# A change to a kernel

A Trainium2 kernel in raw Bass. Each change is traced through the code before it is run; then its result is given, and at the end why.

## The inputs

The reference program's inputs, by name, type and shape:

~~~text
x: float32 [32, 64, 256]
cond_1024: float32 [32, 256]
L0_cond_Wx: float32 [256, 1024]
L0_cond_Wh: float32 [256, 1024]
L0_cond_b: float32 [1024]
L0_ffn_k0: bool [512, 1024]
L0_ffn_k1: bool [1024, 1024]
L0_ffn_k2: bool [1024, 256]
L0_ffn_s0: float32 []
L0_ffn_s1: float32 []
L0_ffn_s2: float32 []
~~~

## The kernel

This version passes the check below. Parts that the changes do not touch are left out, as marked.

~~~python
import concourse.bass as bass
from concourse import mybir
from contextlib import ExitStack
from itertools import accumulate
import math
F32 = mybir.dt.float32
F32R = mybir.dt.float32r
F16 = mybir.dt.float16
F8 = mybir.dt.float8e5
I32 = mybir.dt.int32
U32 = mybir.dt.uint32
U8 = mybir.dt.uint8
ALU = mybir.AluOpType
ACT = mybir.ActivationFunctionType
AX = mybir.AxisListType
P = 128
B = 32
T = 64
NJ = 8
NWK = 4
WARM = 16
HS = 1024.0
S0 = 2.0 ** -7
S1 = 2.0 ** -6
SIGNS = 0x80808080
ONE1 = 0x24242424
ONE2 = 0x3C3C3C3C
GROUPS = ((0, 4), (4, 8))
FLAT = "p a b c -> p (a b c)"
CHUNKS = ((0, 8), (8, 8), (16, 8), (24, 8), (32, 8), (40, 12), (52, 12))
N1, N2 = 5, 6
NW = B * CHUNKS[N1][1]
X_BANKS = (6, 7, 4, 5, 0, 1, 2, 3)
WX_GROUPS = ((0, 1, 0, 2), (0, 1, 2, 4), (1, 2, 0, 2), (1, 2, 2, 4), (0, 2, 4, 6), (0, 2, 6, 8))
X2_STEPS = (1, 2)
X3_STEPS = (4, 5)
W0_STEPS = (0, 3, 6)
W1_STEPS = (7, 8)
W2_STEPS = (15,)
AHEAD_O = 6
MIX_STEP, MIXES = 10, 32
CHORES, EVICTIONS = 1.3, 1.7
STEP, CHAIN, CHAIN_MIN, LOW, AHEAD, KEEP = 0.87, 2.46, 2.87, 0.33, 0.30, 0.05
def fill(t):
    return 3.4 if t < 0 else 1.8 if t < 1 else 2.3 if t < 9 else 2.2 if t < 16 else 2.3
class Seen:
    def __init__(self, eng):
        self.eng = eng
        self.past = {}
    def wait_ge(self, sem, value):
        if self.past.get(sem.name, 0) < value:
            self.past[sem.name] = value
            self.eng.wait_ge(sem, value)
def matmuls(tile):
    return {"x": 6, 0: 4, 1: 16, "o": 4, "p1": 8, "p2": 8, "p3": 8, "p4": 8, "p5": 8, "p6": 8, "p7": 8}[tile[0]]
def width(tile):
    if tile[0] == "x":
        return 512
    return NW if str(tile[0])[0] == "p" else B * CHUNKS[tile[1]][1]
def cost(tile):
    return 0.229 if tile[0] == "x" else 0.000422 * width(tile)
def vector_cost(tile):
    return 0.05 + 0.0011 * width(tile)
def act_cost(tile):
    return 0.48 if tile[0] == "y" else 0.67 if tile[0] == "x" else 0.95 if tile[:2] == (0, N1) else 0.38
def pool_cost(chore):
    return {"mix": 0.65, "y": 0.74, 0: 0.93}[chore[0]]
def tile_order():
    def third(c, m):
        at = (2, 2, 3, 4, 5, 6, 6, 7) if c == 0 else (0, 1, 2, 3, 4, 5, 6, 6) if c < N1 - 1 else (1, 2, 3, 4, 5, 6, 6, 7)
        return [((0, c + 1, n), 4) for n in range(8) if at[n] == m]
    at_o = (5, 5, 6, 6, 7, 7)
    order = [(("x", i, j), 6) for i in (1, 2) for j in range(NJ)]
    for m in range(8):
        order += [(("x", 3, n), 6) for n in range(NJ) if (0, 1, 2, 3, 4, 5, 6, 8)[n] == m] + [((0, 0, m), 4)]
    order.append((("x", 3, 7), 6))
    for c in range(N1):
        for m in range(8):
# ... lines 79 to 87 left out
    def products(q, *ms):
        return [(("p" + str(q), m), a) for m in ms for a in range(8)]
    def outs(c, *ks):
        return [(("o", c, k), a) for k in ks for a in range(4)]
    others = outs(N1 - 1, *range(8))
    order = left + others[:10]
# ... lines 94 to 102 left out
def make_plan():
    pe, act, dve, pool = ([[] for _ in range(T + 2)] for _ in range(4))
    bank, before = {}, {}
# ... lines 106 to 110 left out
    chores = []
    ahead = 0.0
    def ready(tile, a, t):
        if tile[0] == "x":
            inputs = t >= (-1, -1, 3, 6)[tile[1]]
        elif tile[0] == 0:
            inputs = t >= sum(CHUNKS[tile[1]])
        elif tile[0] == 1:
            inputs = (0, tile[1], a // 2) in emptied
        elif tile[0] == "p1":
            inputs = (0, N1, a // 2) in paired
        elif tile[0] == "p2":
            inputs = (0, N1, 4 + a // 2) in paired and ("p1", tile[1]) in emptied
        else:
            inputs = (1, tile[1], tile[2]) in emptied
            first = tile[1] > 0 and tile[2] == 0 and a == 0
            inputs = inputs and (not first or all(("y", tile[1] - 1, mo) in emptied for mo in range(2)))
        return inputs and (before.get(tile) is None or before[tile] in emptied)
    def place(tile):
        if tile[0] in ("x", 0, 1, "p1", "p3", "p4", "p5") and tile not in bank:
            bank[tile], before[tile] = free.pop(0)
        elif tile[0] in ("p2", "p6", "p7") and tile not in bank:
            old = ({"p2": "p1", "p6": "p5", "p7": "p6"}[tile[0]], tile[1])
            bank[tile], before[tile] = bank[old], old
    order, done, piece, credit = tile_order(), {}, 0, 0.0
    left = order[0][1]
    for t in range(-1, T):
        credit = min(credit, 1.0) + fill(t)
        finished, spent = [], 0.0
# ... lines 140 to 165 left out
                finished.append((tile, spent))
            elif tile[2] == 7:
                finished += [(("y", tile[1], mo), spent) for mo in range(2)]
        if 0 <= t and any(tile[0] == "x" for tile, _ in pe[t]):
            pe[t].sort(key=lambda p: p[0][0] == "x")
            ends = list(accumulate(cost(tile) for tile, _ in pe[t]))
            finished = [(tile, at) for (tile, a), at in zip(pe[t], ends) if a + 1 == matmuls(tile)]
        late, held = [], []
        if MIX_STEP <= t < MIX_STEP + MIXES:
            chores.append(("mix", t - MIX_STEP))
        chores.sort(key=lambda x: (x[0] != 0, x[0] == "mix"))
        while chores and 0 <= t < T and sum(map(pool_cost, pool[t] + chores[:1])) <= CHORES:
            pool[t].append(chores.pop(0))
        paired.update(pool[t])
        for tile, at in sorted(kept + finished, key=lambda x: x[0][0] == "y"):
# ... lines 181 to 192 left out
        if t == T - 1:
            now = list(todo)
        else:
            time = ahead + STEP + spent - CHAIN - KEEP - LOW * (t in W2_STEPS)
            now = []
            for x in todo:
                if len(now) < 2 or sum(map(vector_cost, now + [x])) <= time:
# ... lines 200 to 210 left out
        order[piece] = (order[piece][0], left)
    for tile, n in order[piece:]:
        for _ in range(n):
# ... lines 214 to 218 left out
        free.sort(key=lambda b: empty_at[b[1]])
# ... lines 220 to 233 left out
def lstm_ffn(nc, x_d, small_d, wx_d, wh_d, k0_d, k1_d, k2_d, out_d):
    ctx = ExitStack()
    with ctx:
        def sb(name, shape, dt):
            return ctx.enter_context(nc.sbuf_tensor(name, shape, dt))
        def pb(name):
            return ctx.enter_context(nc.psum_tensor(name, [P, 512], F32))
        def sem(name):
            return ctx.enter_context(nc.semaphore("s_" + name))
        x = sb("x", [P, 2, T * B], F32)
        xs = sb("xs", [P, 2, 2, 2, 512], F32R)
# ... lines 245 to 247 left out
        biasS = sb("biasS", [P, NJ], F32)
        sc = sb("sc", [P, 16], F32)
        mx = sb("mx", [P, 8], F32)
        max2 = sb("max2", [P, 2], F32)
        sci = sb("sci", [P, 10], I32)
        hz = sb("hz", [P, 2, 2, B], F16)
        k0 = sb("k0", [P, 2, 512], U32)
        k1 = sb("k1", [P, 8 * 256], U32)
        k2 = sb("k2", [P, 8 * 64], U32)
# ... lines 257 to 259 left out
        h1 = sb("h1", [P, 2, 16 * NW], F16)
# ... lines 261 to 272 left out
        mix = sb("mix", [P, 4, 4, 512], F8)
# ... lines 274 to 276 left out
        bias, sv = small[:, 2 * B:2 * B + NJ], small[:, 2 * B + NJ:2 * B + NJ + 3]
        wx = xw[:, 12:14]
# ... lines 279 to 284 left out
        def cut(flat, first, *shape):
            part = flat[:, first:first + math.prod(shape)]
            names = ["a", "b", "c", "d"][:len(shape)]
            return part.rearrange(f"p ({' '.join(names)}) -> p {' '.join(names)}", **dict(zip(names, shape)))
# ... lines 289 to 301 left out
        c22, c21 = cut(h2flat, 0, 4, 2, NW), cut(h2flat, 8 * NW, 4, 2, NW)
        a11, a21, a12, a22 = (w1[:, 4 * j:4 * j + 4, 512 * i:512 * i + 512] for j in range(2) for i in range(2))
        h1s = [cut(h1[:, c % 2], 0, 8, 2, B * CHUNKS[c][1]) for c in range(N1)] + [b1]
        G = [pb("G0"), pb("G1")]
        ACC = [pb("ACC0"), pb("ACC1")]
        WK = [pb(f"WK{i}") for i in range(NWK)]
        TILE = WK + ACC + G
        scale2, scale = (sci[:, n:n + 1].bitcast(F32) for n in (2, 3))
        scale_h0, half_x0, half_gain0 = (sci[:, n:n + 1].bitcast(F32) for n in (7, 8, 9))
        FAC = sc[:, 15:16]
        dwh = [sem(f"dwh{g}") for g in range(4)]
        dwx = [sem(f"dwx{g}") for g in range(len(WX_GROUPS))]
        dx0 = [sem(f"dx0_{k}") for k in range(2)]
        dx = [sem(f"dx{i}") for i in range(1, 4)]
        dsmall, dk0, dk1, dk2 = (sem(n) for n in ("dsmall", "dk0", "dk1", "dk2"))
        dy = [sem(f"dy{mo}") for mo in range(2)]
        wxh, wxl, whi, wlo, xh, xl = (sem(n) for n in ("wxh", "wxl", "whi", "wlo", "xh", "xl"))
        xh0, xh1 = sem("xh0"), sem("xh1")
        zeroed, maxed, max_all, scaled, biased, signed, hz_hi, hz_lo = (
            sem(n) for n in ("zeroed", "maxed", "max_all", "scaled", "biased", "signed", "hz_hi", "hz_lo"))
        w0_made, w1_made, w2_made = (sem(n) for n in ("w0_made", "w1_made", "w2_made"))
# ... lines 323 to 325 left out
        x_mm, x_out, o_mm = sem("x_mm"), sem("x_out"), sem("o_mm")
# ... lines 327 to 335 left out
        pe_plan, act_plan, dve_plan, pool_plan, bank, before = make_plan()
        def layer_dst(tile, part):
            return h1s[tile[1]][:, tile[2], part] if tile[0] == 0 else h2[:, tile[2], part, 0:width(tile)]
        def layer_src(tile):
            return TILE[bank[tile]][:, 0:width(tile)]
        def term(i, k):
            return (t1f, t23[:, 0], t23[:, 1], t4f)[i][:, k]
        def steps_of(c):
            return slice(B * CHUNKS[c][0], B * sum(CHUNKS[c]))
        def out_sum(c, mo):
            return TILE[bank["y", mo]] if c == N2 else ACC[mo]
# ... lines 347 to 349 left out
        def wait_x_out(e, tile):
            e.wait_ge(x_out, NJ * tile[1] + tile[2] + 1)
        def wait_x_hi(e, i, k):
            if i == 0 and k == 0:
                e.wait_ge(xh0, 1)
            elif i == 1:
                e.wait_ge(xh1, k + 1)
            else:
                e.wait_ge(xh, 2 * max(i - 1, 0) + k)
        def wx_group(k, j):
            return next(n for n, (k0, k1, j0, j1) in enumerate(WX_GROUPS) if k0 <= k < k1 and j0 <= j < j1)
        def wx_part(v, g):
            k0, k1, j0, j1 = WX_GROUPS[g]
            return v[:, k0:k1, j0:j1].rearrange("p k j c -> p k (j c)")
# ... lines 364 to 367 left out
            def load_wx(g):
                eng.dma_start(wx_part(wx, g), wx_part(wx_d, g)).then_inc(dwx[g], 16)
# ... lines 370 to 394 left out
        def _(eng):
            e = Seen(eng)
            def step(t):
# ... lines 398 to 414 left out
                for g, (j0, j1) in enumerate(GROUPS):
                    for j in range(j0, j1):
                        for k in range(2):
                            ins = eng.matmul(G[g][:, 64 * (j - j0):64 * (j - j0 + 1)], w16[:, 0, j, k],
                                             pair[:, k].rearrange("p a b -> p (a b)"),
                                             start=False, stop=j == j1 - 1 and k == 1, skip_group_check=True)
                    ins.then_inc(gates[g])
            def x_matmul(tile, a):
                _, i, j = tile
# ... lines 424 to 426 left out
                    k, wp, xp = ((0, 0, 0), (1, 0, 0), (0, 0, 1), (1, 0, 1), (0, 1, 0), (1, 1, 0))[a]
                else:
                    k, wp, xp = ((0, 0, 0), (0, 1, 0), (1, 0, 0), (1, 1, 0), (0, 0, 1), (1, 0, 1))[a]
                if wp:
                    e.wait_ge(wxl, wx_group(k, j) + 1)
                else:
                    e.wait_ge(wxh, wx_group(k, j) + 1)
                if xp:
                    e.wait_ge(xl, 2 * i + k + 1)
                else:
                    wait_x_hi(e, i, k)
                ins = eng.matmul(TILE[bank[tile]][:, :], wxs[:, wp, k, j], xs[:, i % 2, xp, k], start=a == 0, stop=a == 5)
                if a == 5:
                    ins.then_inc(x_mm)
            def layer_matmul(tile, a):
                layer, c, m = tile
# ... lines 443 to 447 left out
                    w, rhs = w0[:, k, 128 * m:128 * m + 128], h16[:, s0:s0 + n, k, part]
                else:
                    e.wait_ge(lo_made[0], 8 * c + k + 1)
                    e.wait_ge(w1_made, 2)
                    w, rhs = w1[:, k, 128 * m:128 * m + 128], h1s[c][:, k, part]
                last = a == matmuls(tile) - 1
                ins = eng.matmul(layer_src(tile), w, rhs, start=a == 0, stop=last)
                if last:
                    ins.then_inc(n2_mm if c == N2 else l_mm[layer])
            def product_matmul(tile, a):
                q, m = int(tile[0][1]), tile[1]
                k, part = a // 2, a % 2
                if q < 3:
                    e.wait_ge(r1_lo, 4 * (q - 1) + k + 1)
                    e.wait_ge(w1_made, 2)
                elif q == 3:
                    e.wait_ge(mixed, MIXES)
                    e.wait_ge(lo22, k + 1)
                else:
# ... lines 467 to 525 left out
            def matmul(tile, a):
                if a == 0 and tile[0] != "o":
                    wait_empty(before[tile])
                if tile[0] == "x":
                    x_matmul(tile, a)
                elif tile[0] == "o" and tile[1] >= N1:
                    last_out_matmul(tile, a)
                elif tile[0] == "o":
                    out_matmul(tile, a)
                elif tile[0] in (0, 1):
                    layer_matmul(tile, a)
                else:
                    product_matmul(tile, a)
# ... lines 539 to 555 left out
        def _(eng):
            e = Seen(eng)
            def wx_hi(g):
                e.wait_ge(dwx[g], 16)
                eng.activation(wx_part(wxs[:, 0], g), wx_part(wx, g), ACT.Copy).then_inc(wxh)
            def w_hi(g):
                e.wait_ge(scaled, 3 if g == 0 else 2)
                eng.activation(w16[:, 0, 2 * g:2 * g + 2].rearrange(FLAT), wh[:, 2 * g:2 * g + 2].rearrange(FLAT),
                               ACT.Copy, scale=scale2 if g == 0 else scale).then_inc(whi)
            def x_hi(i, k):
                if i == 0:
                    e.wait_ge(dx0[k], 16)
                else:
                    e.wait_ge(dx[i - 1], 16)
                    e.wait_ge(x_mm, NJ * (i - 1))
                eng.activation(xs[:, i % 2, 0, k, :], x[:, k, 512 * i:512 * i + 512], ACT.Copy).then_inc(xh)
            def x_empty(tile):
                _, i, j = tile
                e.wait_ge(x_mm, NJ * i + j + 1)
                e.wait_ge(biased, 2)
                if i == 3:
                    e.wait_ge(wxl, len(WX_GROUPS))
                    e.wait_ge(wlo, 4)
                eng.activation(xw[:, 4 * i:4 * i + 4, j], TILE[bank[tile]][:, :].rearrange("p (u c) -> p u c", c=128),
                               ACT.Identity, bias=biasS[:, j:j + 1], scale=2.0 if j < 2 else 1.0).then_inc(x_out)
            def seed(t, g):
                if t % 16 == 0:
                    wait_x_out(e, ("x", t // 16, 3 if t == 0 and g == 0 else 7))
                src = xw[:, t // 4, 4 * g:4 * g + 4].rearrange("p j (t b) -> p j t b", t=4)[:, :, t % 4]
                eng.activation(G[g][:, 0:256].rearrange("p (j h b) -> p j h b", h=2, b=B),
                               src.unsqueeze(2).broadcast_to((P, 4, 2, B)), ACT.Copy,
                               scale=half_x0 if t == 0 else half_x).then_inc(seeded[g])
            def layer_hi(tile):
                layer, c, m = tile
                e.wait_ge(l_mm[layer], 8 * c + m + 1)
                if layer == 0 and 2 <= c < N1:
                    e.wait_ge(l_mm[1], 8 * (c - 1))
                if layer == 0 and c == N1:
                    e.wait_ge(seeded[1], 32)
                    eng.activation(r1[:, m], layer_src(tile), ACT.Relu).then_inc(r1_made)
                if layer == 1 and c > 0:
                    if m < 7:
                        e.wait_ge(o_mm, 7 * (c - 1) + m + 1)
                    else:
                        e.wait_ge(acc_mm[1], c)
                eng.activation(layer_dst(tile, 0), layer_src(tile), ACT.Relu).then_inc(hi_made[layer])
            def p1_copy(tile):
                e.wait_ge(prod_mm[1], tile[1] + 1)
                e.wait_ge(seeded[1], 32)
                eng.activation(p1s[:, tile[1]], layer_src(tile), ACT.Copy).then_inc(p1_made)
            def c11_hi(tile):
                e.wait_ge(prod_mm[2], tile[1] + 1)
                e.wait_ge(l_mm[1], 8 * (N1 - 1))
                eng.activation(c11[:, tile[1], 0], layer_src(tile), ACT.Relu).then_inc(c_hi[11])
            def empty(tile):
                if tile[0] == "x":
                    x_empty(tile)
                elif tile[0] == "p1":
                    p1_copy(tile)
                elif tile[0] == "y":
                    y_copy(tile)
                elif tile[0] == "p2":
                    c11_hi(tile)
                else:
                    layer_hi(tile)
            def y_copy(tile):
                _, c, mo = tile
                e.wait_ge(acc_mm[mo], c + 1)
                e.wait_ge(signed, 6)
                e.wait_ge(y_made[mo], c)
                eng.activation(ty[:, mo], ACC[mo][:, 0:width(tile)], ACT.Copy, scale=FAC).then_inc(y_out[mo])
            def n2_relu(k):
                e.wait_ge(n2_mm, 2 * k + 1)
                e.wait_ge(seeded[1], T)
                if k >= 2:
                    e.wait_ge(t_made[2], k - 1)
                eng.activation(r12[:, k % 2], layer_src((0, N2, k)), ACT.Relu).then_inc(r12_made)
            def n2_hi(k):
                e.wait_ge(n2_mm, 2 * k + 2)
                eng.activation(b22[:, k, 0], layer_src((0, N2, 4 + k)), ACT.Relu).then_inc(hi22)
            def term_hi(i, k):
                e.wait_ge(t_made[i], k + 1)
                eng.activation(tq[:, i, k, 0], term(i, k), ACT.Copy).then_inc(t_hi[i])
            def p5_copy(m):
                e.wait_ge(prod_mm[5], m + 1)
                e.wait_ge(t_made[2], 4)
                if m >= 2:
                    e.wait_ge(c_sum[21], m - 1)
                eng.activation(d5[:, m % 2], layer_src(("p5", m)), ACT.Copy).then_inc(p5_made)
            def c_split(q, m):
                src, dst = {12: (c12f, c12), 22: (c22f, c22), 21: (c21f, c21)}[q]
                e.wait_ge(c_sum[q], m + 1)
                if q == 12:
                    e.wait_ge(l_mm[1], 8 * N1)
                else:
                    e.wait_ge(acc_mm[1], N1)
                eng.activation(dst[:, m, 0], src[:, m % 2], ACT.Relu).then_inc(c_hi[q])
# ... lines 653 to 678 left out
            seed(0, 1)
            for tile in act_plan[-1]:
                x_empty(tile)
            for t in range(T):
                for g, (j0, j1) in enumerate(GROUPS):
                    e.wait_ge(added[g], t + 1)
                    eng.activation(tT[:, B * j0:B * j1], aT[:, j0:j1].rearrange("p j b -> p (j b)"), ACT.Tanh,
                                   scale=half_gain0 if t == 0 else half_gain).then_inc(tanhed[g])
                if t + 1 < T:
                    seed(t + 1, 0)
                e.wait_ge(c_made, t + 1)
                eng.activation(tC[:, :, :].rearrange("p j b -> p (j b)"), cD[:, :], ACT.Tanh, scale=0.5).then_inc(c_tanh)
                if t + 1 < T:
                    seed(t + 1, 1)
                if t + 1 in X2_STEPS:
                    x_hi(2, X2_STEPS.index(t + 1))
                if t + 1 in X3_STEPS:
                    x_hi(3, X3_STEPS.index(t + 1))
                for tile in act_plan[t]:
                    empty(tile)
            for tile in act_plan[T]:
# ... lines 700 to 715 left out
        def _(eng):
            e = Seen(eng)
            def wx_lo(g):
                src, hi, lo = (wx_part(v, g) for v in (wx, wxs[:, 0], wxs[:, 1]))
                e.wait_ge(wxh, g + 1)
                eng.tensor_tensor(lo, src, hi.bitcast(F32), ALU.subtract).then_inc(wxl)
            def w_max(g):
                e.wait_ge(dwh[g], 16)
                eng.tensor_reduce(mx[:, g:g + 1], wh[:, 2 * g:2 * g + 2].rearrange(FLAT), op=ALU.max, axis=AX.X,
                                  apply_absolute_value=True).then_inc(maxed)
            def w_lo(g):
                src, hi, lo = (v[:, 2 * g:2 * g + 2].rearrange(FLAT) for v in (wh, w16[:, 0], w16[:, 1]))
                e.wait_ge(whi, g + 1)
                eng.scalar_tensor_tensor(lo, src, scale2 if g == 0 else scale, hi, ALU.mult, ALU.subtract).then_inc(wlo)
            def x_lo(i, k):
                wait_x_hi(e, i, k)
                eng.tensor_tensor(xs[:, i % 2, 1, k, :], x[:, k, 512 * i:512 * i + 512], xs[:, i % 2, 0, k, :].bitcast(F32),
                                  ALU.subtract).then_inc(xl)
            def layer_lo(tile):
                e.wait_ge(hi_made[tile[0]], 8 * tile[1] + tile[2] + 1)
                eng.scalar_tensor_tensor(layer_dst(tile, 1), layer_src(tile), 0.0, layer_dst(tile, 0),
                                         ALU.max, ALU.subtract).then_inc(lo_made[tile[0]])
            def c11_lo(tile):
                e.wait_ge(c_hi[11], tile[1] + 1)
                eng.scalar_tensor_tensor(c11[:, tile[1], 1], layer_src(tile), 0.0, c11[:, tile[1], 0],
                                         ALU.max, ALU.subtract).then_inc(c_lo[11])
            def y_add(c, mo):
                at = x[:, mo, steps_of(c)]
                if c < N1:
                    e.wait_ge(acc_mm[mo], c + 1)
                else:
                    e.wait_ge(fin_mm[c][mo], 1)
                eng.scalar_tensor_tensor(at, out_sum(c, mo)[:, 0:B * CHUNKS[c][1]], FAC, at, ALU.mult,
                                         ALU.add).then_inc(fin_y[c][mo])
            def empty(tile):
                if tile[0] == "p2":
                    c11_lo(tile)
                else:
                    layer_lo(tile)
# ... lines 755 to 764 left out
            def term_lo(i, k):
                e.wait_ge(t_hi[i], k + 1)
                eng.tensor_tensor(tq[:, i, k, 1], term(i, k), tq[:, i, k, 0], ALU.subtract).then_inc(t_lo[i])
            def q_sum(m):
                e.wait_ge(prod_mm[3], m + 1)
                e.wait_ge(p1_made, m + 1)
                e.wait_ge(t_made[0], 4)
                eng.tensor_tensor(qs[:, m], layer_src(("p3", m)), p1s[:, m], ALU.add).then_inc(q_made)
            def c12_sum(m):
                e.wait_ge(prod_mm[6], m + 1)
                e.wait_ge(q_made, m + 1)
                if m >= 2:
                    e.wait_ge(c_hi[12], m - 1)
                eng.tensor_tensor(c12f[:, m % 2], layer_src(("p6", m)), qs[:, m], ALU.add).then_inc(c_sum[12])
            def c22_sum(m):
                e.wait_ge(prod_mm[7], m + 1)
                e.wait_ge(p1_made, m + 1)
                if m >= 2:
                    e.wait_ge(c_hi[22], m - 1)
                    e.wait_ge(d_made, m - 1)
                eng.tensor_tensor(c22f[:, m % 2], layer_src(("p7", m)), p1s[:, m], ALU.add).then_inc(c_sum[22])
            def c21_sum(m):
                e.wait_ge(prod_mm[4], m + 1)
                e.wait_ge(d_made, m + 1)
                if m >= 2:
                    e.wait_ge(c_hi[21], m - 1)
                eng.tensor_tensor(c21f[:, m % 2], layer_src(("p4", m)), d5[:, m % 2], ALU.add).then_inc(c_sum[21])
            def c_rest(q, m):
                src, dst = {12: (c12f, c12), 22: (c22f, c22), 21: (c21f, c21)}[q]
                e.wait_ge(c_hi[q], m + 1)
                eng.scalar_tensor_tensor(dst[:, m, 1], src[:, m % 2], 0.0, dst[:, m, 0], ALU.max,
                                         ALU.subtract).then_inc(c_lo[q])
            def signs():
                e.wait_ge(dsmall, 16)
                bits = sv[:, 0:3].bitcast(I32)
                eng.tensor_scalar(sign0[:, :].bitcast(I32), bits[:, 0:1], 31, SIGNS - (1 << 32), ALU.arith_shift_right,
                                  ALU.bitwise_and).then_inc(signed)
                eng.tensor_scalar(sign1[:, :].bitcast(I32), bits[:, 1:2], 31, SIGNS - (1 << 32), ALU.arith_shift_right,
                                  ALU.bitwise_and).then_inc(signed)
                eng.tensor_scalar(sc[:, 11:13].bitcast(I32), bits[:, 0:2], 0x7FFFFFFF, None, ALU.bitwise_and).then_inc(signed)
                e.wait_ge(signed, 3)
                eng.tensor_scalar(sign1[:, :].bitcast(I32), sign1[:, :].bitcast(I32), (SIGNS | ONE1) - (1 << 32), None,
                                  ALU.bitwise_xor).then_inc(signed)
                eng.tensor_tensor(sc[:, 14:15], sc[:, 11:12], sc[:, 12:13], ALU.mult).then_inc(signed)
                e.wait_ge(signed, 5)
                eng.scalar_tensor_tensor(sc[:, 15:16], sc[:, 14:15], 8.0 / (HS * S0 * S1), sv[:, 2:3], ALU.mult,
                                         ALU.mult).then_inc(signed)
                e.wait_ge(signed, 6)
                e.wait_ge(zeroed, 3)
            def w0_make(n):
                a, b = k0[:, 0], k0[:, 1]
                if n == 0:
                    e.wait_ge(dk0, 16)
                    eng.tensor_tensor(a, a, b, ALU.bitwise_xor).then_inc(w0_made)
                elif n == 1:
                    eng.tensor_scalar(b, b, seven[:, :], sign0[:, :], ALU.logical_shift_left,
                                      ALU.bitwise_xor).then_inc(w0_made)
                else:
                    e.wait_ge(w0_made, 2)
                    eng.scalar_tensor_tensor(a, a, 5, b, ALU.logical_shift_left, ALU.bitwise_or).then_inc(w0_made)
            def w1_make(n):
                part = k1[:, 1024 * n:1024 * n + 1024]
                e.wait_ge(dk1, 16)
                eng.tensor_scalar(part, part, seven[:, :], sign1[:, :], ALU.logical_shift_left,
                                  ALU.bitwise_xor).then_inc(w1_made)
            def w2_make():
                e.wait_ge(dk2, 16)
                eng.tensor_scalar(k2[:, :], k2[:, :], 7, SIGNS | ONE2, ALU.logical_shift_left,
                                  ALU.bitwise_xor).then_inc(w2_made)
            e.wait_ge(dx0[0], 16)
            eng.tensor_copy(xs[:, 0, 0, 0, :], x[:, 0, 0:512]).then_inc(xh0)
            wx_lo(0)
            x_lo(0, 0)
# ... lines 838 to 841 left out
            e.wait_ge(dsmall, 16)
            eng.tensor_scalar(biasS[:, 0:2], bias[:, 0:2], 2.0, None, ALU.mult).then_inc(biased)
            eng.tensor_scalar(biasS[:, 2:8], bias[:, 2:8], 1.0, None, ALU.mult).then_inc(biased)
            w_max(0)
            eng.tensor_reduce(mx[:, 5:6], small[:, 0:2 * B], op=ALU.max, axis=AX.X,
                              apply_absolute_value=True).then_inc(maxed)
            wx_lo(4)
            for g in range(1, 4):
                w_max(g)
            e.wait_ge(zeroed, 2)
            e.wait_ge(maxed, 5)
            eng.tensor_reduce(mx[:, 6:7], mx[:, 0:5], op=ALU.max, axis=AX.X).then_inc(maxed)
            eng.tensor_scalar(mx[:, 7:8], mx[:, 5:6], 2.0 ** -16, None, ALU.max).then_inc(maxed)
            wx_lo(5)
            e.wait_ge(max_all, 1)
            eng.tensor_scalar(sci[:, 0:2], max2[:, :].bitcast(I32), 0x7F800000, None, ALU.bitwise_and).then_inc(scaled)
            e.wait_ge(scaled, 1)
            for n, at, mul, add in ((3, 0, -1.0, 267 << 23), (2, 0, -1.0, 268 << 23), (7, 1, -1.0, 267 << 23),
                                    (5, 0, -1.0, 276 << 23), (6, 0, 1.0, -(24 << 23))):
                eng.tensor_scalar(sci[:, n:n + 1], sci[:, at:at + 1], mul, float(add), ALU.mult, ALU.add).then_inc(scaled)
            eng.scalar_tensor_tensor(sci[:, 9:10], sci[:, 0:1], float(-(154 << 23)), sci[:, 1:2], ALU.add,
                                     ALU.add).then_inc(scaled)
            e.wait_ge(scaled, 7)
            eng.tensor_scalar(sci[:, 8:9], sci[:, 9:10], -1.0, float(252 << 23), ALU.mult, ALU.add).then_inc(scaled)
            x_lo(1, 0)
            w_lo(0)
            x_lo(1, 1)
            for g in range(1, 4):
                w_lo(g)
            e.wait_ge(hz_hi, 1)
            eng.scalar_tensor_tensor(hz[:, :, 1], h0, scale_h0, hz[:, :, 0], ALU.mult, ALU.subtract).then_inc(hz_lo)
            signs()
            for t in range(T):
                tg, ti, tf, to = (tT[:, 64 * i:64 * i + 64] for i in range(4))
                for g, (j0, j1) in enumerate(GROUPS):
                    e.wait_ge(gates[g], t + 1)
                    eng.tensor_reduce(aT[:, j0:j1], G[g][:, 0:256].rearrange("p (j h b) -> p j b h", h=2, b=B), op=ALU.add,
                                      axis=AX.X).then_inc(added[g])
                e.wait_ge(tanhed[0], t + 1)
                if t == 0:
                    eng.scalar_tensor_tensor(cD[:, :], ti, 1.0, tg, ALU.add, ALU.mult).then_inc(c_made)
                else:
                    eng.scalar_tensor_tensor(vT[:, :], ti, 1.0, tg, ALU.add, ALU.mult)
# ... lines 885 to 890 left out
                eng.tensor_scalar(oP[:, :, :].rearrange("p j b -> p (j b)"), to, HS / 2, HS / 2, ALU.mult,
                                  ALU.add).then_inc(o_made)
                e.wait_ge(c_tanh, t + 1)
                e.wait_ge(o_made, t + 1)
                eng.tensor_tensor(h16[:, t, :, 0], oP[:, :, :], tC[:, :, :], ALU.mult).then_inc(hh_made)
                eng.tensor_tensor(h32[:, t % 2], oP[:, :, :], tC[:, :, :], ALU.mult).then_inc(h32_made)
                e.wait_ge(h32_made, t + 1)
                eng.tensor_tensor(h16[:, t, :, 1], h32[:, t % 2], h16[:, t, :, 0], ALU.subtract).then_inc(hl_made)
                if t in X2_STEPS:
                    x_lo(2, X2_STEPS.index(t))
                if t in X3_STEPS:
                    x_lo(3, X3_STEPS.index(t))
                if t in W0_STEPS:
                    w0_make(W0_STEPS.index(t))
                if t in W1_STEPS:
                    w1_make(W1_STEPS.index(t))
                if t in W2_STEPS:
                    w2_make()
                for tile in dve_plan[t]:
# ... lines 910 to 936 left out
        def _(eng):
            eng.memset(zero[:, :], 0.0).then_inc(zeroed)
            eng.memset(mx[:, 4:5], 2.0 ** -67).then_inc(zeroed)
            eng.memset(seven[:, :], 7).then_inc(zeroed)
            eng.wait_ge(maxed, 7)
            eng.partition_all_reduce(max2[:, :], mx[:, 6:8], P, bass.bass_isa.ReduceOp.max).then_inc(max_all)
            eng.wait_ge(dx[0], 16)
            for k in range(2):
                eng.tensor_copy(xs[:, 1, 0, k, :], x[:, k, 512:1024]).then_inc(xh1)
            def mix_part(n):
                q, k, cols = n // 8, n % 8 // 2, slice(256 * (n % 2), 256 * (n % 2) + 256)
                u, v, op = ((a21, a22, ALU.add), (mix[:, 0], a11, ALU.subtract), (a11, a21, ALU.subtract),
                            (a12, mix[:, 1], ALU.subtract))[q]
                eng.wait_ge(w1_made, 2)
                if q in (1, 3):
                    eng.wait_ge(mixed, 8 * q)
                eng.tensor_tensor(mix[:, q, k, cols], u[:, k, cols], v[:, k, cols], op, saturate=False).then_inc(mixed)
            def term_lo(i, k):
                eng.wait_ge(t_hi[i], k + 1)
                eng.tensor_tensor(tq[:, i, k, 1], term(i, k), tq[:, i, k, 0], ALU.subtract).then_inc(t_lo[i])
            def term4(k):
                eng.wait_ge(t_made[1], k + 1)
                eng.wait_ge(r1_made, 4 + k + 1)
                eng.tensor_tensor(t4f[:, k], r1[:, 4 + k], t23[:, 0, k], ALU.subtract).then_inc(t_made[3])
            def y_add(c, mo):
                at = x[:, mo, steps_of(c)]
                eng.wait_ge(y_out[mo], c + 1)
                eng.tensor_tensor(at, at, ty[:, mo], ALU.add).then_inc(y_made[mo])
            def r1_rest(m):
                eng.wait_ge(r1_made, m + 1)
                eng.wait_ge(hi_made[0], 8 * N1 + m + 1)
                eng.tensor_tensor(b1[:, m, 1], r1[:, m], b1[:, m, 0], ALU.subtract).then_inc(r1_lo)
            for t in range(T):
                if pool_plan[t]:
                    eng.wait_ge(hl_made, t + 1)
                for chore in pool_plan[t]:
                    if chore[0] == "mix":
                        mix_part(chore[1])
                    elif chore[0] == "y":
                        y_add(chore[1], chore[2])
# ... lines 977 to 985 left out
def kernel(x, cond_1024, L0_cond_Wx, L0_cond_Wh, L0_cond_b, L0_ffn_k0, L0_ffn_k1, L0_ffn_k2, L0_ffn_s0, L0_ffn_s1,
# ... lines 987 to 990 left out
    def gate_order(w):
        return np.concatenate([w[..., 768:1024], w[..., 0:768]], axis=-1)
    def gate_tiles(w):
        return gate_order(np.asarray(w)).reshape(2, P, NJ, 128).transpose(1, 2, 0, 3)
    def bits(k):
        return np.ascontiguousarray(np.asarray(k)).view(np.uint32)
# ... lines 997 to 1002 left out
        ], axis=1),
        "wx": gate_tiles(L0_cond_Wx).transpose(0, 2, 1, 3),
# ... lines 1005 to 1011 left out
    for name, v in a.items():
        v = np.ascontiguousarray(v)
        arrays["in_" + name] = v
        args.append(nc.dram_tensor("in_" + name, v.shape, mybir.dt.from_np(v.dtype), kind="ExternalInput").ap())
    args.append(nc.dram_tensor("out_y", (P, 2, T * B), F32, kind="ExternalOutput").ap())
# ... lines 1017 to 1021 left out
~~~

## The check

Each version is built for the chip and then run in the instruction-level simulator with its race detector on. The run must end, and the outputs must be finite and agree with the reference within bounds. A version can fail by a data race, a semaphore race, a deadlock, NaN or inf, wrong values, a read of memory that it has not written, or a refusal by the build. The simulator fills memory that was never written with NaN and refuses most reads of bytes that still belong to an earlier tile.

## Change 1, to the kernel above

~~~diff
--- before.py
+++ after.py
@@ -32,13 +32,19 @@
 NW = B * CHUNKS[N1][1]
 X_BANKS = (6, 7, 4, 5, 0, 1, 2, 3)
 WX_GROUPS = ((0, 1, 0, 2), (0, 1, 2, 4), (1, 2, 0, 2), (1, 2, 2, 4), (0, 2, 4, 6), (0, 2, 6, 8))
-X2_STEPS = (1, 2)
-X3_STEPS = (4, 5)
-W0_STEPS = (0, 3, 6)
-W1_STEPS = (7, 8)
+X3_MAX_STEPS = (0, 1)
+X3_SCALE_STEP = 2
+X3_LO_STEPS = (6, 7)
+W0_STEPS = (2, 3, 4)
+W1_STEPS = (5, 5, 8, 10)
 W2_STEPS = (15,)
+X3_CHORES = {0: (("x2_lo", 0),), 1: (("x3_max",),), 2: (("x2_lo", 1),), 3: (("wx_scale", 0, 0), ("wx_scale", 1, 0)),
+             4: (("wx16_hi", 0, 0), ("wx16_hi", 1, 0)), 5: (("x3_hi", 0), ("x3_hi", 1)), 6: (("wx16_lo", 0, 0),),
+             7: (("wx16_lo", 1, 0),), 8: (("wx_scale", 0, 1), ("wx_scale", 1, 1)), 9: (("wx16_hi", 0, 1), ("wx16_hi", 1, 1)),
+             10: (("wx16_lo", 0, 1),), 11: (("wx16_lo", 1, 1),)}
+X3_READY = 9
 AHEAD_O = 6
-MIX_STEP, MIXES = 10, 32
+MIX_STEP, MIXES = 12, 32
 CHORES, EVICTIONS = 1.3, 1.7
 STEP, CHAIN, CHAIN_MIN, LOW, AHEAD, KEEP = 0.87, 2.46, 2.87, 0.33, 0.30, 0.05
 def fill(t):
@@ -58,7 +64,7 @@
         return 512
     return NW if str(tile[0])[0] == "p" else B * CHUNKS[tile[1]][1]
 def cost(tile):
-    return 0.229 if tile[0] == "x" else 0.000422 * width(tile)
+    return (0.216 if tile[1] == 3 else 0.229) if tile[0] == "x" else 0.000422 * width(tile)
 def vector_cost(tile):
     return 0.05 + 0.0011 * width(tile)
 def act_cost(tile):
@@ -72,7 +78,7 @@
     at_o = (5, 5, 6, 6, 7, 7)
     order = [(("x", i, j), 6) for i in (1, 2) for j in range(NJ)]
     for m in range(8):
-        order += [(("x", 3, n), 6) for n in range(NJ) if (0, 1, 2, 3, 4, 5, 6, 8)[n] == m] + [((0, 0, m), 4)]
+        order += [(("x", 3, n), 6) for n in range(NJ) if (2, 3, 3, 4, 5, 6, 7, 8)[n] == m] + [((0, 0, m), 4)]
     order.append((("x", 3, 7), 6))
     for c in range(N1):
         for m in range(8):
@@ -112,7 +118,7 @@
     ahead = 0.0
     def ready(tile, a, t):
         if tile[0] == "x":
-            inputs = t >= (-1, -1, 3, 6)[tile[1]]
+            inputs = t >= (-1, -1, 3, X3_READY)[tile[1]]
         elif tile[0] == 0:
             inputs = t >= sum(CHUNKS[tile[1]])
         elif tile[0] == 1:
@@ -166,15 +172,16 @@
                 finished.append((tile, spent))
             elif tile[2] == 7:
                 finished += [(("y", tile[1], mo), spent) for mo in range(2)]
-        if 0 <= t and any(tile[0] == "x" for tile, _ in pe[t]):
-            pe[t].sort(key=lambda p: p[0][0] == "x")
+        if 0 <= t and any(tile[0] == "x" and tile[1] < 3 for tile, _ in pe[t]):
+            pe[t].sort(key=lambda p: p[0][0] == "x" and p[0][1] < 3)
             ends = list(accumulate(cost(tile) for tile, _ in pe[t]))
             finished = [(tile, at) for (tile, a), at in zip(pe[t], ends) if a + 1 == matmuls(tile)]
         late, held = [], []
         if MIX_STEP <= t < MIX_STEP + MIXES:
             chores.append(("mix", t - MIX_STEP))
+        pool[t] += X3_CHORES.get(t, ())
         chores.sort(key=lambda x: (x[0] != 0, x[0] == "mix"))
-        while chores and 0 <= t < T and sum(map(pool_cost, pool[t] + chores[:1])) <= CHORES:
+        while chores and t not in X3_CHORES and 0 <= t < T and sum(map(pool_cost, pool[t] + chores[:1])) <= CHORES:
             pool[t].append(chores.pop(0))
         paired.update(pool[t])
         for tile, at in sorted(kept + finished, key=lambda x: x[0][0] == "y"):
@@ -193,7 +200,7 @@
         if t == T - 1:
             now = list(todo)
         else:
-            time = ahead + STEP + spent - CHAIN - KEEP - LOW * (t in W2_STEPS)
+            time = ahead + STEP + spent - CHAIN - KEEP - LOW * (t in W2_STEPS + W1_STEPS)
             now = []
             for x in todo:
                 if len(now) < 2 or sum(map(vector_cost, now + [x])) <= time:
@@ -250,6 +257,9 @@
         mx = sb("mx", [P, 8], F32)
         max2 = sb("max2", [P, 2], F32)
         sci = sb("sci", [P, 10], I32)
+        mxx = sb("mxx", [P, 10], F32)
+        max2x = sb("max2x", [P, 2], F32)
+        scx = sb("scx", [P, 6], I32)
         hz = sb("hz", [P, 2, 2, B], F16)
         k0 = sb("k0", [P, 2, 512], U32)
         k1 = sb("k1", [P, 8 * 256], U32)
@@ -302,6 +312,8 @@
         c22, c21 = cut(h2flat, 0, 4, 2, NW), cut(h2flat, 8 * NW, 4, 2, NW)
         a11, a21, a12, a22 = (w1[:, 4 * j:4 * j + 4, 512 * i:512 * i + 512] for j in range(2) for i in range(2))
         h1s = [cut(h1[:, c % 2], 0, 8, 2, B * CHUNKS[c][1]) for c in range(N1)] + [b1]
+        wx16 = cut(h1[:, 1], 0, 2, 2, NJ, 128)
+        x3p = cut(h1[:, 1], 4 * NJ * 128, 2, 2, 512)
         G = [pb("G0"), pb("G1")]
         ACC = [pb("ACC0"), pb("ACC1")]
         WK = [pb(f"WK{i}") for i in range(NWK)]
@@ -309,6 +321,7 @@
         scale2, scale = (sci[:, n:n + 1].bitcast(F32) for n in (2, 3))
         scale_h0, half_x0, half_gain0 = (sci[:, n:n + 1].bitcast(F32) for n in (7, 8, 9))
         FAC = sc[:, 15:16]
+        scale_wx, scale_x3, descale, descale2 = (scx[:, n:n + 1].bitcast(F32) for n in (2, 3, 4, 5))
         dwh = [sem(f"dwh{g}") for g in range(4)]
         dwx = [sem(f"dwx{g}") for g in range(len(WX_GROUPS))]
         dx0 = [sem(f"dx0_{k}") for k in range(2)]
@@ -316,7 +329,9 @@
         dsmall, dk0, dk1, dk2 = (sem(n) for n in ("dsmall", "dk0", "dk1", "dk2"))
         dy = [sem(f"dy{mo}") for mo in range(2)]
         wxh, wxl, whi, wlo, xh, xl = (sem(n) for n in ("wxh", "wxl", "whi", "wlo", "xh", "xl"))
-        xh0, xh1 = sem("xh0"), sem("xh1")
+        xh0, xh1, xl2 = sem("xh0"), sem("xh1"), sem("xl2")
+        guarded, x_maxed, x_max_all, x_scaled = (sem(n) for n in ("guarded", "x_maxed", "x_max_all", "x_scaled"))
+        wxs16, wx16h, wx16l, x3h, x3l = (sem(n) for n in ("wxs16", "wx16h", "wx16l", "x3h", "x3l"))
         zeroed, maxed, max_all, scaled, biased, signed, hz_hi, hz_lo = (
             sem(n) for n in ("zeroed", "maxed", "max_all", "scaled", "biased", "signed", "hz_hi", "hz_lo"))
         w0_made, w1_made, w2_made = (sem(n) for n in ("w0_made", "w1_made", "w2_made"))
@@ -427,11 +442,20 @@
                     k, wp, xp = ((0, 0, 0), (1, 0, 0), (0, 0, 1), (1, 0, 1), (0, 1, 0), (1, 1, 0))[a]
                 else:
                     k, wp, xp = ((0, 0, 0), (0, 1, 0), (1, 0, 0), (1, 1, 0), (0, 0, 1), (1, 0, 1))[a]
+                if i == 3:
+                    e.wait_ge(wx16l if wp else wx16h, 2 * (j // 4) + k + 1)
+                    e.wait_ge(x3l if xp else x3h, k + 1)
+                    ins = eng.matmul(TILE[bank[tile]][:, :], wx16[:, wp, k, j], x3p[:, xp, k], start=a == 0, stop=a == 5)
+                    if a == 5:
+                        ins.then_inc(x_mm)
+                    return
                 if wp:
                     e.wait_ge(wxl, wx_group(k, j) + 1)
                 else:
                     e.wait_ge(wxh, wx_group(k, j) + 1)
-                if xp:
+                if xp and i == 2:
+                    e.wait_ge(xl2, k + 1)
+                elif xp:
                     e.wait_ge(xl, 2 * i + k + 1)
                 else:
                     wait_x_hi(e, i, k)
@@ -448,7 +472,7 @@
                     w, rhs = w0[:, k, 128 * m:128 * m + 128], h16[:, s0:s0 + n, k, part]
                 else:
                     e.wait_ge(lo_made[0], 8 * c + k + 1)
-                    e.wait_ge(w1_made, 2)
+                    e.wait_ge(w1_made, len(W1_STEPS))
                     w, rhs = w1[:, k, 128 * m:128 * m + 128], h1s[c][:, k, part]
                 last = a == matmuls(tile) - 1
                 ins = eng.matmul(layer_src(tile), w, rhs, start=a == 0, stop=last)
@@ -459,7 +483,7 @@
                 k, part = a // 2, a % 2
                 if q < 3:
                     e.wait_ge(r1_lo, 4 * (q - 1) + k + 1)
-                    e.wait_ge(w1_made, 2)
+                    e.wait_ge(w1_made, len(W1_STEPS))
                 elif q == 3:
                     e.wait_ge(mixed, MIXES)
                     e.wait_ge(lo22, k + 1)
@@ -576,8 +600,12 @@
                 if i == 3:
                     e.wait_ge(wxl, len(WX_GROUPS))
                     e.wait_ge(wlo, 4)
+                    e.wait_ge(wx16l, 2 * (j // 4) + 2)
+                    gain = descale2 if j < 2 else descale
+                else:
+                    gain = 2.0 if j < 2 else 1.0
                 eng.activation(xw[:, 4 * i:4 * i + 4, j], TILE[bank[tile]][:, :].rearrange("p (u c) -> p u c", c=128),
-                               ACT.Identity, bias=biasS[:, j:j + 1], scale=2.0 if j < 2 else 1.0).then_inc(x_out)
+                               ACT.Identity, bias=biasS[:, j:j + 1], scale=gain).then_inc(x_out)
             def seed(t, g):
                 if t % 16 == 0:
                     wait_x_out(e, ("x", t // 16, 3 if t == 0 and g == 0 else 7))
@@ -588,6 +616,8 @@
             def layer_hi(tile):
                 layer, c, m = tile
                 e.wait_ge(l_mm[layer], 8 * c + m + 1)
+                if layer == 0 and c == 1:
+                    e.wait_ge(x_mm, 4 * NJ)
                 if layer == 0 and 2 <= c < N1:
                     e.wait_ge(l_mm[1], 8 * (c - 1))
                 if layer == 0 and c == N1:
@@ -679,6 +709,7 @@
             seed(0, 1)
             for tile in act_plan[-1]:
                 x_empty(tile)
+            x_hi(2, 0)
             for t in range(T):
                 for g, (j0, j1) in enumerate(GROUPS):
                     e.wait_ge(added[g], t + 1)
@@ -690,10 +721,8 @@
                 eng.activation(tC[:, :, :].rearrange("p j b -> p (j b)"), cD[:, :], ACT.Tanh, scale=0.5).then_inc(c_tanh)
                 if t + 1 < T:
                     seed(t + 1, 1)
-                if t + 1 in X2_STEPS:
-                    x_hi(2, X2_STEPS.index(t + 1))
-                if t + 1 in X3_STEPS:
-                    x_hi(3, X3_STEPS.index(t + 1))
+                if t == 0:
+                    x_hi(2, 1)
                 for tile in act_plan[t]:
                     empty(tile)
             for tile in act_plan[T]:
@@ -723,6 +752,32 @@
                 e.wait_ge(dwh[g], 16)
                 eng.tensor_reduce(mx[:, g:g + 1], wh[:, 2 * g:2 * g + 2].rearrange(FLAT), op=ALU.max, axis=AX.X,
                                   apply_absolute_value=True).then_inc(maxed)
+            def wx_max(n):
+                for g in ((0, 1), (2, 3), (4, 5), (4, 5))[n]:
+                    e.wait_ge(dwx[g], 16)
+                eng.tensor_reduce(mxx[:, n:n + 1], wx[:, n % 2, 4 * (n // 2):4 * (n // 2) + 4].rearrange("p j c -> p (j c)"),
+                                  op=ALU.max, axis=AX.X, apply_absolute_value=True).then_inc(x_maxed)
+            def x3_max(k):
+                e.wait_ge(dx[2], 16)
+                eng.tensor_reduce(mxx[:, 5 + k:6 + k], x[:, k, 1536:2048], op=ALU.max, axis=AX.X,
+                                  apply_absolute_value=True).then_inc(x_maxed)
+                if k == 1:
+                    e.wait_ge(guarded, 2)
+                    e.wait_ge(x_maxed, 6)
+                    eng.tensor_reduce(mxx[:, 8:9], mxx[:, 0:5], op=ALU.max, axis=AX.X).then_inc(x_maxed)
+                    eng.tensor_reduce(mxx[:, 9:10], mxx[:, 5:8], op=ALU.max, axis=AX.X).then_inc(x_maxed)
+            def x3_lo(k):
+                e.wait_ge(x3h, k + 1)
+                eng.scalar_tensor_tensor(x3p[:, 1, k], x[:, k, 1536:2048], scale_x3, x3p[:, 0, k], ALU.mult,
+                                         ALU.subtract).then_inc(x3l)
+            def x3_scale():
+                e.wait_ge(x_max_all, 1)
+                eng.tensor_scalar(scx[:, 0:2], max2x[:, :].bitcast(I32), 0x7F800000, None, ALU.bitwise_and).then_inc(x_scaled)
+                e.wait_ge(x_scaled, 1)
+                eng.tensor_scalar(scx[:, 2:4], scx[:, 0:2], -1.0, float(267 << 23), ALU.mult, ALU.add).then_inc(x_scaled)
+                for n, add in ((4, 153), (5, 152)):
+                    eng.scalar_tensor_tensor(scx[:, n:n + 1], scx[:, 0:1], float(-(add << 23)), scx[:, 1:2], ALU.add,
+                                             ALU.add).then_inc(x_scaled)
             def w_lo(g):
                 src, hi, lo = (v[:, 2 * g:2 * g + 2].rearrange(FLAT) for v in (wh, w16[:, 0], w16[:, 1]))
                 e.wait_ge(whi, g + 1)
@@ -823,7 +878,7 @@
                     e.wait_ge(w0_made, 2)
                     eng.scalar_tensor_tensor(a, a, 5, b, ALU.logical_shift_left, ALU.bitwise_or).then_inc(w0_made)
             def w1_make(n):
-                part = k1[:, 1024 * n:1024 * n + 1024]
+                part = k1[:, 512 * n:512 * n + 512]
                 e.wait_ge(dk1, 16)
                 eng.tensor_scalar(part, part, seven[:, :], sign1[:, :], ALU.logical_shift_left,
                                   ALU.bitwise_xor).then_inc(w1_made)
@@ -845,6 +900,7 @@
             w_max(0)
             eng.tensor_reduce(mx[:, 5:6], small[:, 0:2 * B], op=ALU.max, axis=AX.X,
                               apply_absolute_value=True).then_inc(maxed)
+            wx_max(0)
             wx_lo(4)
             for g in range(1, 4):
                 w_max(g)
@@ -852,6 +908,7 @@
             e.wait_ge(maxed, 5)
             eng.tensor_reduce(mx[:, 6:7], mx[:, 0:5], op=ALU.max, axis=AX.X).then_inc(maxed)
             eng.tensor_scalar(mx[:, 7:8], mx[:, 5:6], 2.0 ** -16, None, ALU.max).then_inc(maxed)
+            wx_max(1)
             wx_lo(5)
             e.wait_ge(max_all, 1)
             eng.tensor_scalar(sci[:, 0:2], max2[:, :].bitcast(I32), 0x7F800000, None, ALU.bitwise_and).then_inc(scaled)
@@ -863,6 +920,7 @@
                                      ALU.add).then_inc(scaled)
             e.wait_ge(scaled, 7)
             eng.tensor_scalar(sci[:, 8:9], sci[:, 9:10], -1.0, float(252 << 23), ALU.mult, ALU.add).then_inc(scaled)
+            wx_max(2)
             x_lo(1, 0)
             w_lo(0)
             x_lo(1, 1)
@@ -870,6 +928,7 @@
                 w_lo(g)
             e.wait_ge(hz_hi, 1)
             eng.scalar_tensor_tensor(hz[:, :, 1], h0, scale_h0, hz[:, :, 0], ALU.mult, ALU.subtract).then_inc(hz_lo)
+            wx_max(3)
             signs()
             for t in range(T):
                 tg, ti, tf, to = (tT[:, 64 * i:64 * i + 64] for i in range(4))
@@ -896,14 +955,17 @@
                 eng.tensor_tensor(h32[:, t % 2], oP[:, :, :], tC[:, :, :], ALU.mult).then_inc(h32_made)
                 e.wait_ge(h32_made, t + 1)
                 eng.tensor_tensor(h16[:, t, :, 1], h32[:, t % 2], h16[:, t, :, 0], ALU.subtract).then_inc(hl_made)
-                if t in X2_STEPS:
-                    x_lo(2, X2_STEPS.index(t))
-                if t in X3_STEPS:
-                    x_lo(3, X3_STEPS.index(t))
+                if t in X3_MAX_STEPS:
+                    x3_max(X3_MAX_STEPS.index(t))
+                if t == X3_SCALE_STEP:
+                    x3_scale()
+                if t in X3_LO_STEPS:
+                    x3_lo(X3_LO_STEPS.index(t))
                 if t in W0_STEPS:
                     w0_make(W0_STEPS.index(t))
-                if t in W1_STEPS:
-                    w1_make(W1_STEPS.index(t))
+                for n in range(len(W1_STEPS)):
+                    if W1_STEPS[n] == t:
+                        w1_make(n)
                 if t in W2_STEPS:
                     w2_make()
                 for tile in dve_plan[t]:
@@ -938,6 +1000,8 @@
             eng.memset(zero[:, :], 0.0).then_inc(zeroed)
             eng.memset(mx[:, 4:5], 2.0 ** -67).then_inc(zeroed)
             eng.memset(seven[:, :], 7).then_inc(zeroed)
+            eng.memset(mxx[:, 4:5], 2.0 ** -33).then_inc(guarded)
+            eng.memset(mxx[:, 7:8], 2.0 ** -67).then_inc(guarded)
             eng.wait_ge(maxed, 7)
             eng.partition_all_reduce(max2[:, :], mx[:, 6:8], P, bass.bass_isa.ReduceOp.max).then_inc(max_all)
             eng.wait_ge(dx[0], 16)
@@ -947,7 +1011,7 @@
                 q, k, cols = n // 8, n % 8 // 2, slice(256 * (n % 2), 256 * (n % 2) + 256)
                 u, v, op = ((a21, a22, ALU.add), (mix[:, 0], a11, ALU.subtract), (a11, a21, ALU.subtract),
                             (a12, mix[:, 1], ALU.subtract))[q]
-                eng.wait_ge(w1_made, 2)
+                eng.wait_ge(w1_made, len(W1_STEPS))
                 if q in (1, 3):
                     eng.wait_ge(mixed, 8 * q)
                 eng.tensor_tensor(mix[:, q, k, cols], u[:, k, cols], v[:, k, cols], op, saturate=False).then_inc(mixed)
@@ -966,11 +1030,49 @@
                 eng.wait_ge(r1_made, m + 1)
                 eng.wait_ge(hi_made[0], 8 * N1 + m + 1)
                 eng.tensor_tensor(b1[:, m, 1], r1[:, m], b1[:, m, 0], ALU.subtract).then_inc(r1_lo)
+            def x2_lo(k):
+                eng.wait_ge(xh, 2 + k + 1)
+                eng.tensor_tensor(xs[:, 0, 1, k, :], x[:, k, 1024:1536], xs[:, 0, 0, k, :].bitcast(F32),
+                                  ALU.subtract).then_inc(xl2)
+            def x3_max_all():
+                eng.wait_ge(x_maxed, 8)
+                eng.partition_all_reduce(max2x[:, :], mxx[:, 8:10], P, bass.bass_isa.ReduceOp.max).then_inc(x_max_all)
+            def wx16_parts(k, half):
+                js = slice(4 * half, 4 * half + 4)
+                return (v.rearrange("p j c -> p (j c)") for v in (wx[:, k, js], wx16[:, 0, k, js], wx16[:, 1, k, js]))
+            def wx_scale(k, half):
+                src, hi, lo = wx16_parts(k, half)
+                eng.wait_ge(x_scaled, 2)
+                eng.wait_ge(wxl, len(WX_GROUPS))
+                eng.tensor_scalar(src, src, scale_wx, None, ALU.mult).then_inc(wxs16)
+            def wx16_hi(k, half):
+                src, hi, lo = wx16_parts(k, half)
+                eng.wait_ge(wxs16, 2 * half + k + 1)
+                eng.tensor_copy(hi, src).then_inc(wx16h)
+            def wx16_lo(k, half):
+                src, hi, lo = wx16_parts(k, half)
+                eng.wait_ge(wx16h, 2 * half + k + 1)
+                eng.tensor_tensor(lo, src, hi, ALU.subtract).then_inc(wx16l)
+            def x3_hi(k):
+                eng.wait_ge(x_scaled, 2)
+                eng.tensor_scalar(x3p[:, 0, k], x[:, k, 1536:2048], scale_x3, None, ALU.mult).then_inc(x3h)
             for t in range(T):
                 if pool_plan[t]:
                     eng.wait_ge(hl_made, t + 1)
                 for chore in pool_plan[t]:
-                    if chore[0] == "mix":
+                    if chore[0] == "x2_lo":
+                        x2_lo(chore[1])
+                    elif chore[0] == "x3_max":
+                        x3_max_all()
+                    elif chore[0] == "wx16_hi":
+                        wx16_hi(chore[1], chore[2])
+                    elif chore[0] == "wx16_lo":
+                        wx16_lo(chore[1], chore[2])
+                    elif chore[0] == "x3_hi":
+                        x3_hi(chore[1])
+                    elif chore[0] == "wx_scale":
+                        wx_scale(chore[1], chore[2])
+                    elif chore[0] == "mix":
                         mix_part(chore[1])
                     elif chore[0] == "y":
                         y_add(chore[1], chore[2])
~~~

### Trace

1. Hunks, in order.
- Constants: X3 steps and `X3_CHORES`; `W1_STEPS` grows to four entries; MIX_STEP becomes 12.
- `cost`, `tile_order`, `ready`: x group 3 is planned later, from step 9.
- `make_plan`: sorts only x groups below 3, puts `X3_CHORES` into `pool`, widens LOW.
- Buffers: `mxx` [P,10], `max2x` [P,2], `scx` [P,6]; views `wx16`, `x3p` over `h1[:, 1]`.
- Semaphores: xl2, guarded, x_maxed, x_max_all, x_scaled, wxs16, wx16h, wx16l, x3h, x3l.
- PE: group 3 uses fp16 operands; group 2 rests wait `xl2`; w1 waits become 4.
- ACT: gain `descale`; `layer_hi` waits `x_mm` 32; `x_hi(2, *)` moves earlier, `x_hi(3, *)` goes.
- DVE: wx_max, x3_max, x3_scale, x3_lo arrive; `x_lo(2/3)` go; w1 is made in quarters.
- Pool: two memsets, x2_lo, x3_max_all, wx_scale, wx16_hi, wx16_lo, x3_hi.

2. Do the aliased views fit? `h1` has 16*NW = 16*384 = 6144 fp16 per half. `wx16` takes 2*2*8*128 = 4096 from 0, and `x3p` takes 2*2*512 = 2048 from 4*8*128 = 4096. The end is 6144, exactly the half.

3. Who else writes `h1[:, 1]`? Chunk 1 of layer 0 is first (`c % 2`). ACT's `layer_hi` now has `e.wait_ge(x_mm, 4 * NJ)`, so all 32 x tiles are done before the first overwrite. DVE's `layer_lo` waits on `hi_made`, behind it. That wait protects the old readers.

4. Maxima. x_maxed rises by four from wx_max(0..3), to 5 and 6 from x3_max(0), x3_max(1), and to 7 and 8 from the two final reductions. The reductions wait `guarded` 2 and `x_maxed` 6; Pool waits 8. Columns: 0..3 and guard 4 for weights, 5..6 and guard 7 for x. wx_max(0) covers k=0, j 0..3, groups 0 and 1; n=1 groups 2 and 3; n=2 and 3 groups 4 and 5. Every input byte has its DMA wait.

5. Scales. With exponents Ew and Ex, `267 << 23` gives 2^(140-Ew), placing the maximum in [2^13, 2^14), inside fp16. Undoing both scales needs biased exponent Ew+Ex-153, as n=4 gives; n=5 gives twice that, for j < 2. The guards give Ew at least 94 and Ex at least 60, so the smallest descale exponent is 1, still normal.

6. Can ACT read `descale` before DVE writes it, given that Pool waits only `x_scaled` 2? The ACT read follows `x_mm` for group 3; that matmul waited `x3l`, produced by DVE at steps 6 and 7, several dependent DVE steps after x3_scale at step 2. The Trainium skill's PSUM page calls the VectorE queue strict FIFO, and the recurrence's waits separate these by whole steps.

7. Weight halves. wx_scale runs (0,0),(1,0),(0,1),(1,1), so wxs16 is 1,2,3,4, matching `2 * half + k + 1`; wx16h and wx16l follow the same order. The in-place write to `wx` waits `wxl` 6, and the maxima are behind `x_scaled`. `x_empty` of group 3 overwrites `xw[:, 12:16, j]`, aliasing `wx`; it waits `wx16l` `2 * (j // 4) + 2`, so its own half is finished. Half 1 may still be worked on, in other columns.

8. w1: four parts of 512 words cover 2048; W1_STEPS 5,5,8,10 gives four increments, and consumers wait `len(W1_STEPS)` = 4.

9. Which count of `xh` does x2_lo need? The writer is `x_hi(i, k)`, ending `.then_inc(xh)`. The (0,0) part is DVE's, with `xh0`; group 1 is Pool's, with `xh1`. The passing reader is `e.wait_ge(xh, 2 * max(i - 1, 0) + k)`:
- (0,1): 1
- (2,0): 2
- (2,1): 3
- (3,0): 4
- (3,1): 5

The call for (0,1) stands in left-out ACT lines, but the formula fits exactly one such increment, and a second `x_hi(0, 0)` would write the bytes that `xh0` covers.

10. After the change, `x_hi(3, *)` is removed from ACT. Remaining increments: one for (0,1), one from `x_hi(2, 0)` before the loop, one from `x_hi(2, 1)` at t = 0. The final value is 3.
New Pool code: `eng.wait_ge(xh, 2 + k + 1)`. For k=0 it asks 3: late by one, but met once ACT has issued `x_hi(2, 1)` at t=0, which needs `x_mm` 8 and nothing from Pool. For k=1 it asks 4, and no printed increment remains to supply it.

11. Consequences at Pool step 2, `("x2_lo", 1)`. `xl2` stays at 1. PE's group 2 tile reaches `e.wait_ge(xl2, k + 1)` with k=1, asks 2, and stops; its queue then holds the following gates as well. Pool never reaches wx_scale at step 3 either, so wx16h stays 0. ACT's and DVE's later steps starve on `gates` and `added`. No cycle is needed: the missing increment alone stops all engines.

12. Could the count be one higher through unseen lines? Two hidden ACT increments would leave the old (2,0) wait of 2 already met before its data, ordered only by later steps. The formula argues against that, though the lines themselves are left out (653 to 678).

13. Remaining places. Chore costs are safe: `t not in X3_CHORES` is tested before `pool_cost`. x3_max_all at step 1 waits on DVE work of step 1, and DVE's x3_scale at step 2 waits for it; Pool reaches it without any wait on DVE step 2. Pool's operands are all SBUF, as that engine requires. Group 3 pairs fp16 with fp16. Added buffers are 72 bytes per partition.

14. Weighing: counts, aliases and scales agree everywhere except `xh`. That fault occurs on every schedule, early, with earlier accesses ordered. The forecast is a hang on `xh` reaching 4, with the hidden ACT lines as the only reservation.

Verdict before the run: it deadlocks (chance of passing: 10 in 100).

### Result

The version deadlocked.

~~~text
DeadlockException: Deadlock detected!
simulate(): machine quiescent with 41 timeline(s) still parked — deadlock:
  core 0 I-4298: parked on SemWait { wait: SyncWait { sync_type: semaphore, id: 165, ant_name: Some("s_x_mm"), wait_mode: sem_ge_imm, wait_value: Some(17), wait_reg: None }, receive_overhead_ns: 8 }
  core 0 I-436: parked on SemWait { wait: SyncWait { sync_type: semaphore, id: 129, ant_name: Some("s_xl2"), wait_mode: sem_ge_imm, wait_value: Some(2), wait_reg: None }, receive_overhead_ns: 29 }
[cut]
~~~

## Trying a fix

Steps 10 and 11 found it. I-436's `s_xl2` at 2 is PE's wait for `x2_lo(1)`; I-4298's `s_x_mm` at 17 is `x_empty` for ("x", 2, 0), 8*2+0+1. Pool must wait `xh` 2+k. The message is cut before any Pool line.

~~~diff
--- before.py
+++ after.py
@@ -1032,5 +1032,5 @@
                 eng.tensor_tensor(b1[:, m, 1], r1[:, m], b1[:, m, 0], ALU.subtract).then_inc(r1_lo)
             def x2_lo(k):
-                eng.wait_ge(xh, 2 + k + 1)
+                eng.wait_ge(xh, 2 + k)
                 eng.tensor_tensor(xs[:, 0, 1, k, :], x[:, k, 1024:1536], xs[:, 0, 0, k, :].bitcast(F32),
                                   ALU.subtract).then_inc(xl2)
~~~

Pool then waits for `xh` 2 and 3, the counts `wait_x_hi` gives for (2,0) and (2,1), and both increments come without Pool's help. Each follows ACT's wait for `x_mm` 8, so the old readers of `xs[:, 0]` are finished. The other new counts agree on recounting. The risk is a fault beyond step 2 that the hang hid, in the scales or views of group 3, or in the left-out lines. Chance of passing: 85 in 100.

The patched version passed the check.

The run confirms that `xh` 2 and 3 let the program end with outputs within bounds; it was not run on a chip. The patch cures the fault, adds no order and gives nothing up; no other printed place needs mending. "without Pool's help" is too wide: `x_hi(2, 1)` follows recurrence work that rests on Pool's `max_all`. True is that neither increment needs anything behind Pool's new waits.

## Why change 1 failed

The rule, from the code: a wait for a count above the sum of the increments that its semaphore receives is never met. Before the change DVE's `x_lo(2, k)` took its count from `wait_x_hi`, which names the increment of its own high part; the new Pool code wrote the count by hand. A chip would hang as well: the Trainium skill's page on debugging hangs lists unsatisfiable semaphore waits as a cause (not run).

The trace in hindsight. The forecast was right. Steps 9 and 10 decided it, by counting `xh` to 3 against a wait for 4.

One detail is likely false in step 11: "ACT's and DVE's later steps starve on `gates` and `added`". ACT likely stops earlier, in its `x_empty` of tile (2,0), before any later `added`. DVE's stop on `gates` is consistent but not shown. In step 10, "nothing from Pool" is too wide for `x_hi(2, 1)`: the recurrence work before it rests on `max_all`.

Steps 9, 10 and 12 rested on the left-out ACT lines for the (0,1) increment. The hang, together with the pass of the patched version, settles that doubt. The counts in steps 2, 4, 5, 8 and 13 hold on recount.

To carry over. When producers move between engines and some calls are deleted, list every remaining increment of the shared semaphore and compare the last value with each wait that the changed code holds, new or kept, especially where other parts signal through separate semaphores.
